# A change to a kernel

A Trainium2 kernel in raw Bass for eight cores. Each change is traced through the code before it is run; then its result is given, and at the end why.

## The inputs

From the reference program:

~~~python
kernel_name = 'mk_adj_resnorm_d1_adj_256_132656'
_drawn_inputs = setup_inputs
def setup_inputs(seed: int = 0):
    np.random.seed(seed)
    _w = jnp.asarray
    def _rec_inputs():
        import jax
        import jax.numpy as jnp
        _gk = jax.random.key(seed)
        x = -0.0005207 + 1.001 * jax.random.normal(jax.random.fold_in(_gk, 1), (8192, 256), jnp.float32)
        _w = (1.0 + jnp.arange(8192, dtype=jnp.float32)) ** -0.5
        _w = _w / _w.mean()
        _pij = jnp.clip(0.000488281 * _w[:, None] * _w[None, :], 0.0, 1.0)
        _a = jax.random.uniform(jax.random.fold_in(_gk, 2), (8192, 8192)) < _pij
        adj = _a.astype(jnp.int32)
        return x, adj
    x, adj = _rec_inputs()
    def _L0_gnn_setup():
        import jax, jax.numpy as jnp
        import numpy as np
        N, IN_DIM, OUT_DIM = (8192, 256, 256)
        NEG_INF = -1000000000.0
        key = jax.random.key(seed)
        k1, k2, k3, k4 = jax.random.split(key, 4)
        X = jax.random.normal(k1, (N, IN_DIM), dtype=jnp.float32)
        A = jax.random.randint(k2, (N, N), 0, 2).astype(jnp.int32)
        W_fc = jax.random.normal(k3, (IN_DIM, OUT_DIM), dtype=jnp.float32) * (1.0 / np.sqrt(IN_DIM))
        b_fc = jnp.zeros((OUT_DIM,), dtype=jnp.float32)
        w_att = jax.random.normal(k4, (2 * OUT_DIM,), dtype=jnp.float32) * (1.0 / np.sqrt(2 * OUT_DIM))
        b_att = jnp.zeros((), dtype=jnp.float32)
        return {'X': X, 'A': A, 'W_fc': W_fc, 'b_fc': b_fc, 'w_att': w_att, 'b_att': b_att}
    _L0_gnn_all = _L0_gnn_setup()
    _L0_gnn_in = {k: v for k, v in _L0_gnn_all.items() if k in ('W_fc', 'b_fc', 'w_att', 'b_att', )}
    del _L0_gnn_all
    return {
        "x": x,
        "adj": adj,
        "L0_gnn_W_fc": _L0_gnn_in["W_fc"],
        "L0_gnn_b_fc": _L0_gnn_in["b_fc"],
        "L0_gnn_w_att": _L0_gnn_in["w_att"],
        "L0_gnn_b_att": _L0_gnn_in["b_att"],
    }
def setup_inputs(seed=0):
    import zlib
    import numpy as np
    out = dict(_drawn_inputs(seed))
    spreads = {'L0_gnn_b_fc': (0.0, 0.1)}
    factors = {}
    for name, (base, spread) in spreads.items():
        noise = np.random.default_rng([zlib.crc32(name.encode()), seed]).standard_normal(out[name].shape)
        drawn = base * np.exp(spread * noise) if base else spread * noise
        out[name] = jnp.asarray(drawn.astype(out[name].dtype))
    for name, factor in factors.items():
        out[name] = (out[name] * factor).astype(out[name].dtype)
    return out
~~~

## The kernel

This version passes the check below.

~~~python
from contextlib import ExitStack, contextmanager
from math import e as EULER, log
import numpy as np
import concourse.bass as bass
from concourse import mybir
F32 = mybir.dt.float32
F16 = mybir.dt.float16
BF16 = mybir.dt.bfloat16
I32 = mybir.dt.int32
ALU = mybir.AluOpType
ACT = mybir.ActivationFunctionType
AX = mybir.AxisListType
CORES = 8
P = 128
N = 8192
D = 256
KD = D // P
ATT = 2 * KD
WT_COLS = tuple(ATT + k * (D + 1) for k in range(KD + 1))
E1 = D + 1
GS = E1 + 1
ROWS = N // CORES
HALVES = 2
IT = ROWS // HALVES // P
RT = HALVES * IT
HW = IT * P
JT = 4
NB = N // P // JT
NT = NB * JT
CW = JT * HW
XW = JT * D
SIDE = 384
SEG_BLOCKS = (1, 1, 2, 3, 3, 3, 3)
SEGS = len(SEG_BLOCKS)
SEG_START = tuple(sum(SEG_BLOCKS[:s]) for s in range(SEGS + 1))
LAST_BLOCKS = 3
TRANSPOSE_STEP, PROJECT_STEP = 1, 3
RAW, MSK, GR = 5, 6, 4
CHUNKS = [(b, h) for b in range(NB - LAST_BLOCKS) for h in range(HALVES)]
CHUNKS += [(b, h) for h in range(HALVES) for b in range(NB - LAST_BLOCKS, NB)]
NCH = len(CHUNKS)
AT = {c: n for n, c in enumerate(CHUNKS)}
OPENED = {AT[(b, 0)]: b for b in range(NB)}
PARTS = 2
WARM_UP, WARM_ON, WARM_LAST = 23, 24, 24
SOURCE_SLOT, BIAS_SLOT, SUM_SLOT, FOLD_SLOT, GUARD_SLOT = 6, 19, 9, 25, 27
ROW_LOADS_AFTER = 15
CONSTANTS = 12
EPS = 1e-5
NEG_INF = -1.0e9
SCALE = 2.0 ** 10
TINY = 2.0 ** -60
RANGE_MAX, SCORE_MAX, W_MAX, VAR_MAX = 8.0, 1024.0, 2.0, 1.0e30
G_MAX, G_MIN, G_SRC, G_W, G_CONST, G_RANGE, G_ROWS = range(7)
GUARDS = G_ROWS + RT
def segment_of(b):
    return max(s for s in range(SEGS) if SEG_START[s] <= b)
def score_slot(q):
    s = segment_of(q)
    first, slots = AT[(SEG_START[s - 1], 0)], 2 * SEG_BLOCKS[s - 1]
    return first + max(0, slots - 3 - (SEG_START[s + 1] - 1 - q))
def top_slot(s):
    return score_slot(SEG_START[s + 1] - 1)
SPREAD_AT = (None, 1, 3, 6, 12, 18, 24)
SPREAD_BANK = (0, 0, 1, 4, 5, 6, 7)
SPREADS = {n: s for s, n in enumerate(SPREAD_AT) if s}
TOTAL_PIECES = ((6, 0, SIDE - E1), (7, SIDE - E1, 2 * (SIDE - E1)), (5, 2 * (SIDE - E1), D))
SCORED_IN = {n: [q for q in range(1, NB) if score_slot(q) == n] for n in range(NCH)}
TOP_STARTS = {top_slot(s): s for s in range(1, SEGS)}
def build(nc, x_nodes, adjT, WT, W_b, out):
    with ExitStack() as ctx:
        def sb(name, shape, dt=F32):
            return ctx.enter_context(nc.sbuf_tensor(name, shape, dt))
        def sem(name):
            return ctx.enter_context(nc.semaphore(name))
        x_all = sb("x_all", [P, NT, D])
        G = sb("G", [P, GR * JT, 2, GS], F16)
        raw = sb("raw", [P, RAW, CW], I32)
        mask = sb("mask", [P, MSK, CW], F16)
        xb = sb("xb", [P, RT, D])
        y = sb("y", [P, RT, D])
        Zf = sb("Zf", [P, IT, E1 + 3])
        ZT = sb("ZT", [P, 2, D])
        row_consts = sb("row_consts", [P, KD * D + D + 1])
        att_WT = sb("att_WT", [P, ATT + KD * (D + 1)])
        wcol = sb("wcol", [P, 2 * KD, P])
        wd = sb("wd", [P, D + 1])
        ws = sb("ws", [P, D + 1])
        ones = sb("ones", [P, P])
        ident = sb("ident", [P, P])
        diag = sb("diag", [P, P])
        junk_dve = sb("junk_dve", [P, 2, D], BF16)
        junk_src = sb("junk_src", [P, 2, D], BF16)
        xsum = sb("xsum", [P, JT, D])
        prior = sb("prior", [P, E1])
        s_dst = sb("s_dst", [P, NT])
        s_src = sb("s_src", [P, RT])
        e = sb("e", [P, NT])
        top_part = sb("top_part", [P, SEGS])
        top = sb("top", [P, SEGS])
        shift = sb("shift", [P, 1])
        above = sb("above", [P, NT])
        euler = sb("euler", [P, JT])
        top_drop = sb("top_drop", [P, SEGS])
        rescale = sb("rescale", [P, SEGS])
        guard = sb("guard", [P, G_ROWS])
        limit = sb("limit", [P, G_ROWS])
        within = sb("within", [P, GUARDS])
        held = sb("held", [P, 1])
        wtop = sb("wtop", [P, 4])
        flag = sb("flag", [P, 1], I32)
        rden = sb("rden", [P, RT])
        stats = sb("stats", [P, RT, 6])
        mv = sb("mv", [P, RT, 2])
        var = sb("var", [P, RT])
        rstd = sb("rstd", [P, RT])
        shift_out = sb("shift_out", [P, RT])
        mhalf = sb("mhalf", [P, 1])
        warm = sb("warm", [P, 1])
        warm16 = sb("warm16", [P, P], F16)
        step_bias = sb("step_bias", [P, 1])
        banks = ctx.enter_context(nc.psum_tensor("banks", [P, 8, 512], F32))
        Wsb = row_consts[:, 0:KD * D].rearrange("p (k d) -> p k d", k=KD)
        bx, batt = row_consts[:, KD * D:KD * D + D], row_consts[:, KD * D + D:KD * D + D + 1]
        wt_in = [sem("wt_in0"), sem("wt_in1")]
        consts_in = sem("consts_in")
        raw0_in = [sem("raw0_in0"), sem("raw0_in1")]
        x_in = [sem(f"x_in{b}") for b in range(NB)]
        raw_in = [sem(f"raw_in{s}") for s in range(RAW)]
        warm_set, const_set, ident_set = sem("warm_set"), sem("const_set"), sem("ident_set")
        wcol_set, wvec_mm, wvec_set = sem("wcol_set"), sem("wvec_mm"), sem("wvec_set")
        score_set, src_set = sem("score_set"), sem("src_set")
        top_part_set, diag_set, top_mm, top_set = sem("top_part_set"), sem("diag_set"), sem("top_mm"), sem("top_set")
        shift_set, above_set, drop_set = sem("shift_set"), sem("above_set"), sem("drop_set")
        e_set, rescale_set = sem("e_set"), sem("rescale_set")
        den_hi_set, den_set, hi_set, g_set = sem("den_hi_set"), sem("den_set"), sem("hi_set"), sem("g_set")
        mask0_set, mask_set = sem("mask0_set"), sem("mask_set")
        mm_done, tile_done = sem("mm_done"), sem("tile_done")
        rescaled = [sem("rescaled0"), sem("rescaled1")]
        xsum_set, fold_set, prior_mm, prior_set = sem("xsum_set"), sem("fold_set"), sem("prior_mm"), sem("prior_set")
        xb_set, guard_set, checked = sem("xb_set"), sem("guard_set"), sem("checked")
        held_set, held_mm, flag_set, stored = sem("held_set"), sem("held_mm"), sem("flag_set"), sem("stored")
        class Finish:
            def __init__(self, path):
                self.zf_set, self.rden_set = sem(path + "_zf_set"), sem(path + "_rden_set")
                self.zt_mm, self.zt_set, self.y_mm = sem(path + "_zt_mm"), sem(path + "_zt_set"), sem(path + "_y_mm")
                self.y_set, self.stats_set, self.mv_set = sem(path + "_y_set"), sem(path + "_stats_set"), sem(path + "_mv_set")
                self.var_set, self.rstd_set, self.shift_set = sem(path + "_var_set"), sem(path + "_rstd_set"), sem(path + "_shift_set")
                self.out_dve, self.out_act = sem(path + "_out_dve"), sem(path + "_out_act")
        fast, slow = Finish("fast"), Finish("slow")
        gen_step, gen_raw_used = sem("gen_step"), sem("gen_raw_used")
        gen_raw_in = [sem("gen_raw_in0"), sem("gen_raw_in1")]
        gen_src_mm, gen_max, gen_diff, gen_p = sem("gen_src_mm"), sem("gen_max"), sem("gen_diff"), sem("gen_p")
        gen_mm, gen_diag_set, gen_top_set, gen_stored = sem("gen_mm"), sem("gen_diag_set"), sem("gen_top_set"), sem("gen_stored")
        def mask_made(n, part=PARTS - 1):
            return mask_set, (n - 1) * PARTS + part + 1
        def raw_there(n):
            return raw_in[n % RAW], 16 * (n // RAW + (n % RAW > 0))
        def mask_part(part):
            return slice(part * CW // PARTS, (part + 1) * CW // PARTS)
        def bank(r):
            return banks[:, r, :]
        def side(r):
            return banks[:, r, SIDE:SIDE + P]
        def g_slot(b):
            return G[:, b % GR * JT:(b % GR + 1) * JT, :, :]
        def block_done(b):
            return AT[(b, 1)] + 1
        gen_f32 = mask[:, :, :].rearrange("p s w -> p (s w)").bitcast(F32)
        gen_on, gen_score, gen_diffs = (gen_f32[:, k * CW:(k + 1) * CW] for k in range(3))
        gen_probs = raw[:, 2, :].bitcast(F32)
        gen_src = xsum[:, :, :].rearrange("p t d -> p (t d)")
        gen_rows = G[:, :, :, :].rearrange("p t k c -> p (t k c)").bitcast(F32)
        gen_top, gen_peak = gen_rows[:, 0:HW], gen_rows[:, HW:2 * HW]
        gen_diag = Zf[:, :, :].rearrange("p t c -> p (t c)")[:, 0:HW]
        def transpose_sums(pe, f, r):
            pe.wait_ge(f.zf_set, r + 1)
            for k in range(KD):
                last = nc.tensor.transpose(bank(r)[:, k * P:(k + 1) * P], Zf[:, r % IT, k * P:(k + 1) * P], ident[:, :])
            last.then_inc(f.zt_mm, 1)
        def transposed(act, f, r):
            act.wait_ge(f.zt_mm, r + 1)
            if r >= 2:
                act.wait_ge(f.y_mm, r - 1)
            nc.scalar.activation(ZT[:, r % 2, :], bank(r)[:, 0:D], ACT.Copy).then_inc(f.zt_set, 1)
        def y_bank(r):
            return bank(r)[:, D:2 * D]
        def project(pe, f, r):
            pe.wait_ge(f.zt_set, r + 1)
            for k in range(KD):
                last = nc.tensor.matmul(y_bank(r), ZT[:, r % 2, k * P:(k + 1) * P], Wsb[:, k, :], start=(k == 0), stop=(k == KD - 1))
            last.then_inc(f.y_mm, 1)
        def reciprocal(dve, f, r):
            dve.wait_ge(f.zf_set, r + 1)
            nc.vector.reciprocal(rden[:, r:r + 1], Zf[:, r % IT, D:E1]).then_inc(f.rden_set, 1)
        def residual(dve, f, r):
            dve.wait_ge(f.y_mm, r + 1)
            dve.wait_ge(f.rden_set, r + 1)
            nc.vector.scalar_tensor_tensor(out=y[:, r, :], in0=y_bank(r), scalar=rden[:, r:r + 1],
                                           in1=xb[:, r, :], op0=ALU.mult, op1=ALU.add).then_inc(f.y_set, 1)
        def moments(dve, f, r):
            dve.wait_ge(f.y_set, r + 1)
            nc.vector.bn_stats(stats[:, r, :], y[:, r, :]).then_inc(f.stats_set, 1)
        def deviation(dve, f, r):
            dve.wait_ge(f.stats_set, r + 1)
            nc.vector.bn_aggr(mv[:, r, :], stats[:, r, :]).then_inc(f.mv_set, 1)
        def end_of(dve, f, r):
            residual(dve, f, r)
            moments(dve, f, r)
            deviation(dve, f, r)
        def inverse_deviation(pool, f, r):
            pool.wait_ge(f.mv_set, r + 1)
            nc.gpsimd.tensor_scalar(var[:, r:r + 1], mv[:, r, 1:2], EPS, None, ALU.add).then_inc(f.var_set, 1)
            pool.wait_ge(f.var_set, r + 1)
            nc.gpsimd.tensor_tensor(rstd[:, r:r + 1], var[:, r:r + 1], mhalf[:, :], ALU.pow).then_inc(f.rstd_set, 1)
        def on_act(r):
            return IT <= r < RT - 1
        def mean_shift(pool, f, r):
            pool.wait_ge(f.rstd_set, r + 1)
            nc.gpsimd.tensor_scalar(shift_out[:, r:r + 1], mv[:, r, 0:1], rstd[:, r:r + 1], -1.0, ALU.mult, ALU.mult)\
              .then_inc(f.shift_set, 1)
        def normalise_act(act, f, r):
            act.wait_ge(f.shift_set, r - IT + 1)
            nc.scalar.activation(y[:, r, :], y[:, r, :], ACT.Identity, bias=shift_out[:, r:r + 1],
                                 scale=rstd[:, r:r + 1]).then_inc(f.out_act, 1)
        def normalise_dve(dve, f, r):
            dve.wait_ge(f.rstd_set, r + 1)
            nc.vector.tensor_scalar(y[:, r, :], y[:, r, :], mv[:, r, 0:1], rstd[:, r:r + 1],
                                    ALU.subtract, ALU.mult).then_inc(f.out_dve, 1)
        def store(sp, f, r0, r1, done):
            on_dve = sum(not on_act(r) for r in range(r1))
            if any(not on_act(r) for r in range(r0, r1)):
                sp.wait_ge(f.out_dve, on_dve)
            if r1 > on_dve and any(on_act(r) for r in range(r0, r1)):
                sp.wait_ge(f.out_act, r1 - on_dve)
            sp.dma_start(out[:, r0 * D:r1 * D], y[:, r0:r1, :].rearrange("p r d -> p (r d)")).then_inc(done, 16)
        block = ctx.enter_context(nc.Block())
        @contextmanager
        def general_path(engine, ahead, name):
            again = engine.value_load(flag[0:1, 0:1], min_val=0, max_val=1)
            engine.br_cond(again == 0, name, block.end_bb).branch_hint(ahead)
            with nc.body(name, valid_engines=[engine.engine]):
                yield
                engine.br(block.end_bb)
        @block.sync
        def _(sp):
            ahead = sp.mark_branch_hint_location()
            def load_nodes(q):
                sp.dma_start(x_all[:, q * JT:(q + 1) * JT, :], x_nodes[q].rearrange("p (t d) -> p t d", t=JT))\
                  .then_inc(x_in[q], 16)
            for k, (c0, c1) in enumerate(((0, WT_COLS[1]), (WT_COLS[1], WT_COLS[2]))):
                sp.dma_start(att_WT[:, c0:c1], WT[:, c0:c1]).then_inc(wt_in[k], 16)
            for n, (b, h) in enumerate(CHUNKS):
                if n:
                    for q in SCORED_IN[n]:
                        load_nodes(q)
                if n == RAW:
                    sp.wait_ge(mask0_set, JT)
                elif n > RAW:
                    sp.wait_ge(*mask_made(n - RAW))
                if n == 0:
                    for part in range(2):
                        at = slice(part * CW // 2, (part + 1) * CW // 2)
                        sp.dma_start(raw[:, 0, at], adjT[b, h, :, at]).then_inc(raw0_in[part], 16)
                    for q in SCORED_IN[0]:
                        load_nodes(q)
                else:
                    sp.dma_start(raw[:, n % RAW, :], adjT[b, h]).then_inc(raw_in[n % RAW], 16)
                if n == ROW_LOADS_AFTER:
                    sp.dma_start(row_consts[:, :], W_b).then_inc(consts_in, 16)
            store(sp, fast, 0, IT, stored)
            store(sp, fast, IT, RT - 2, stored)
            store(sp, fast, RT - 2, RT - 1, stored)
            store(sp, fast, RT - 1, RT, stored)
            sp.wait_ge(flag_set, 1)
            sp.wait_ge(stored, 16 * 4)
            with general_path(sp, ahead, "general_sp"):
                for h in range(HALVES):
                    for step in range(2 * NB):
                        n = 2 * NB * h + step
                        if n >= 2:
                            sp.wait_ge(gen_raw_used, n - 1)
                        sp.dma_start(raw[:, n % 2, :], adjT[step % NB, h]).then_inc(gen_raw_in[n % 2], 16)
                store(sp, slow, 0, RT, gen_stored)
                sp.wait_ge(gen_stored, 16)
        @block.gpsimd
        def _(pool):
            ahead = pool.mark_branch_hint_location()
            nc.gpsimd.memset(ones[:, :], 1.0).then_inc(const_set, 1)
            nc.gpsimd.memset(ident[:, :], 0.0).then_inc(const_set, 1)
            pool.wait_ge(const_set, 2)
            nc.gpsimd.affine_select(out=ident[:, :], in_=ident[:, :], compare_op=ALU.not_equal, fill=1.0,
                                    base=0, pattern=[[-1, P]], channel_multiplier=1).then_inc(ident_set, 1)
            nc.gpsimd.memset(step_bias[:, :], -100.0).then_inc(const_set, 1)
            nc.gpsimd.memset(euler[:, :], EULER).then_inc(const_set, 1)
            nc.gpsimd.memset(mhalf[:, :], -0.5).then_inc(const_set, 1)
            nc.gpsimd.memset(prior[:, D:E1], N * TINY).then_inc(const_set, 1)
            for column, bound in ((G_MAX, SCORE_MAX), (G_MIN, SCORE_MAX), (G_SRC, SCORE_MAX),
                                  (G_W, W_MAX), (G_CONST, SCORE_MAX), (G_RANGE, RANGE_MAX)):
                nc.gpsimd.memset(limit[:, column:column + 1], bound).then_inc(const_set, 1)
            pool.wait_ge(const_set, CONSTANTS)
            for s in range(1, SEGS):
                pool.wait_ge(drop_set, s)
                nc.gpsimd.tensor_tensor(rescale[:, s:s + 1], euler[:, 0:1], top_drop[:, s:s + 1], ALU.pow)\
                  .then_inc(rescale_set, 1)
                pool.wait_ge(above_set, s)
                for b in range(SEG_START[s], SEG_START[s + 1]):
                    of_block = slice(b * JT, (b + 1) * JT)
                    nc.gpsimd.tensor_tensor(e[:, of_block], euler[:, :], above[:, of_block], ALU.pow).then_inc(e_set, 1)
            for r in range(RT):
                inverse_deviation(pool, fast, r)
                if on_act(r):
                    mean_shift(pool, fast, r)
            pool.wait_ge(flag_set, 1)
            with general_path(pool, ahead, "general_pool"):
                for h in range(HALVES):
                    pool.wait_ge(gen_top_set, h + 1)
                    nc.gpsimd.partition_all_reduce(gen_peak, gen_top, P, bass.bass_isa.ReduceOp.max).then_inc(gen_max, 1)
                    for r in range(h * IT, (h + 1) * IT):
                        inverse_deviation(pool, slow, r)
                        if on_act(r):
                            mean_shift(pool, slow, r)
        @block.scalar
        def _(act):
            ahead = act.mark_branch_hint_location()
            def exponentials():
                act.wait_ge(shift_set, 1)
                nc.scalar.activation(e[:, 0:JT], s_dst[:, 0:JT], ACT.Exp, bias=shift[:, 0:1]).then_inc(e_set, 1)
            def high(b):
                act.wait_ge(x_in[b], 16)
                act.wait_ge(e_set, b + 1)
                if b >= GR:
                    act.wait_ge(mm_done, block_done(b - GR))
                for t in range(JT):
                    j = b * JT + t
                    nc.scalar.activation(g_slot(b)[:, t, 0, 0:D], x_all[:, j, :], ACT.Copy, scale=e[:, j:j + 1])\
                      .then_inc(hi_set, 1)
            def rescale_high(s):
                act.wait_ge(rescale_set, s)
                act.wait_ge(mm_done, block_done(SEG_START[s] - 1))
                for r in range(IT, RT):
                    nc.scalar.activation(bank(r)[:, 0:E1], bank(r)[:, 0:E1], ACT.Copy, scale=rescale[:, s:s + 1])\
                      .then_inc(rescaled[1], 1)
            def to_mask(n):
                act.wait_ge(*raw_there(n))
                if n >= MSK:
                    act.wait_ge(mm_done, n - MSK + 1)
                for part in range(PARTS):
                    at = mask_part(part)
                    nc.scalar.activation(mask[:, n % MSK, at], raw[:, n % RAW, at], ACT.Sigmoid, bias=step_bias[:, 0:1],
                                         scale=200.0).then_inc(mask_set, 1)
            act.dma_start(x_all[:, 0:JT, :], x_nodes[0].rearrange("p (t d) -> p t d", t=JT)).then_inc(x_in[0], 16)
            act.wait_ge(const_set, CONSTANTS)
            nc.scalar.activation(warm[:, :], step_bias[:, :], ACT.Exp)
            exponentials()
            high(0)
            for n, (b, h) in enumerate(CHUNKS):
                if n:
                    to_mask(n)
                if n in OPENED and b and b in SEG_START:
                    rescale_high(segment_of(b))
                if n + 1 in OPENED:
                    high(OPENED[n + 1])
                if n == NCH - 2:
                    for r in range(2):
                        transposed(act, fast, r)
            for r in range(2, RT):
                transposed(act, fast, r)
            for r in range(IT, RT - 1):
                normalise_act(act, fast, r)
            act.wait_ge(flag_set, 1)
            with general_path(act, ahead, "general_act"):
                for n in range(HALVES * NB):
                    act.wait_ge(gen_diff, n + 1)
                    if n:
                        act.wait_ge(gen_mm, n)
                    nc.scalar.activation(gen_probs, gen_diffs, ACT.Exp).then_inc(gen_p, 1)
                    if n % NB == NB - 1:
                        rows = range(n // NB * IT, (n // NB + 1) * IT)
                        for r in rows:
                            transposed(act, slow, r)
                        for r in rows:
                            if on_act(r):
                                normalise_act(act, slow, r)
        @block.vector
        def _(dve):
            ahead = dve.mark_branch_hint_location()
            def scores(q):
                dve.wait_ge(x_in[q], 16)
                if q:
                    dve.wait_ge(wvec_set, 1)
                    vector = wd[:, 0:D]
                else:
                    dve.wait_ge(wvec_mm, 1)
                    vector = bank(6)[:, 0:D]
                for t in range(q * JT, (q + 1) * JT):
                    if t >= 2:
                        dve.wait_ge(score_set, t - 1)
                    nc.vector.tensor_tensor_reduce(out=junk_dve[:, t % 2, :], in0=x_all[:, t, :], in1=vector, scale=1.0,
                                                   scalar=0.0, op0=ALU.mult, op1=ALU.add,
                                                   accum_out=s_dst[:, t:t + 1]).then_inc(score_set, 1)
            def start_top(s):
                dve.wait_ge(score_set, SEG_START[s + 1] * JT)
                nc.vector.tensor_reduce(top_part[:, s:s + 1], s_dst[:, 0:SEG_START[s + 1] * JT], AX.X, ALU.max).then_inc(top_part_set, 1)
                dve.wait_ge(top_part_set, s + 1)
                if s:
                    dve.wait_ge(top_mm, s)
                else:
                    dve.wait_ge(ident_set, 1)
                nc.vector.tensor_scalar(diag[:, :], ident[:, :], top_part[:, s:s + 1], None, ALU.mult).then_inc(diag_set, 1)
            def finish_top(s):
                dve.wait_ge(top_mm, s + 1)
                nc.vector.tensor_reduce(top[:, s:s + 1], side(SPREAD_BANK[s]), AX.X, ALU.max).then_inc(top_set, 1)
                dve.wait_ge(top_set, s + 1)
                if s == 0:
                    nc.vector.tensor_scalar(shift[:, 0:1], top[:, 0:1], -1.0, log(SCALE), ALU.mult, ALU.add).then_inc(shift_set, 1)
                    return
                tiles = slice(SEG_START[s] * JT, SEG_START[s + 1] * JT)
                nc.vector.tensor_tensor(top_drop[:, s:s + 1], top[:, s - 1:s], top[:, s:s + 1], ALU.subtract).then_inc(drop_set, 1)
                nc.vector.tensor_scalar(above[:, tiles], s_dst[:, tiles], top[:, s:s + 1], log(SCALE), ALU.subtract, ALU.add)\
                  .then_inc(above_set, 1)
            def low(b):
                g, tiles = g_slot(b), slice(b * JT, (b + 1) * JT)
                dve.wait_ge(e_set, b + 1)
                if b >= GR:
                    dve.wait_ge(mm_done, block_done(b - GR))
                nc.vector.tensor_copy(g[:, :, 0, D], e[:, tiles]).then_inc(den_hi_set, 1)
                dve.wait_ge(den_hi_set, b + 1)
                nc.vector.tensor_tensor(g[:, :, 1, D], e[:, tiles], g[:, :, 0, D], ALU.subtract).then_inc(den_set, 1)
                for t in range(JT):
                    j = b * JT + t
                    dve.wait_ge(hi_set, j + 1)
                    nc.vector.scalar_tensor_tensor(out=g[:, t, 1, 0:D], in0=x_all[:, j, :], scalar=e[:, j:j + 1],
                                                   in1=g[:, t, 0, 0:D], op0=ALU.mult, op1=ALU.subtract).then_inc(g_set, 1)
            def rescale_low(s):
                dve.wait_ge(rescale_set, s)
                dve.wait_ge(mm_done, AT[(SEG_START[s] - 1, 0)] + 1)
                for r in range(IT):
                    nc.vector.tensor_scalar(bank(r)[:, 0:E1], bank(r)[:, 0:E1], rescale[:, s:s + 1], None, ALU.mult)\
                      .then_inc(rescaled[0], 1)
            def source_score(r):
                if r == 0:
                    dve.wait_ge(wvec_set, 2)
                if r >= 2:
                    dve.wait_ge(src_set, r - 1)
                nc.vector.tensor_tensor_reduce(out=junk_src[:, r % 2, :], in0=x_all[:, r, :], in1=ws[:, 0:D], scale=1.0,
                                               scalar=0.0, op0=ALU.mult, op1=ALU.add,
                                               accum_out=s_src[:, r:r + 1]).then_inc(src_set, 1)
            def add_block(q):
                if q == 1:
                    first = x_all[:, 0:JT, :]
                else:
                    dve.wait_ge(xsum_set, q - 1)
                    first = xsum[:, :, :]
                nc.vector.tensor_tensor(xsum[:, :, :], first, x_all[:, q * JT:(q + 1) * JT, :], ALU.add).then_inc(xsum_set, 1)
            def fold():
                dve.wait_ge(xsum_set, NB - 1)
                nc.vector.tensor_tensor(xsum[:, 0:2, :], xsum[:, 0:2, :], xsum[:, 2:4, :], ALU.add).then_inc(xsum_set, 1)
                dve.wait_ge(xsum_set, NB)
                nc.vector.tensor_tensor(xsum[:, 0, :], xsum[:, 0, :], xsum[:, 1, :], ALU.add).then_inc(fold_set, 1)
            def keep_prior():
                dve.wait_ge(prior_mm, 1)
                for r, c0, c1 in TOTAL_PIECES:
                    nc.vector.tensor_scalar(prior[:, c0:c1], bank(r)[:, E1:E1 + c1 - c0], TINY, None, ALU.mult).then_inc(prior_set, 1)
            def guard_parts():
                dve.wait_ge(top_set, SEGS)
                nc.vector.tensor_copy(guard[:, G_MAX:G_MAX + 1], top[:, SEGS - 1:SEGS]).then_inc(guard_set, 1)
                nc.vector.tensor_reduce(guard[:, G_MIN:G_MIN + 1], s_dst[:, :], AX.X, ALU.min, negate=True).then_inc(guard_set, 1)
                dve.wait_ge(src_set, RT)
                nc.vector.tensor_reduce(guard[:, G_SRC:G_SRC + 1], s_src[:, :], AX.X, ALU.max,
                                        apply_absolute_value=True).then_inc(guard_set, 1)
                dve.wait_ge(consts_in, 16)
                nc.vector.tensor_reduce(guard[:, G_W:G_W + 1], row_consts[:, 0:KD * D], AX.X,
                                        ALU.max, apply_absolute_value=True).then_inc(guard_set, 1)
                for c, value in enumerate((wd[:, D:D + 1], ws[:, D:D + 1], batt)):
                    nc.vector.tensor_copy(wtop[:, c:c + 1], value).then_inc(checked, 1)
                dve.wait_ge(checked, 3)
                nc.vector.tensor_reduce(guard[:, G_CONST:G_CONST + 1], wtop[:, 0:3], AX.X, ALU.max,
                                        apply_absolute_value=True).then_inc(guard_set, 1)
                dve.wait_ge(guard_set, 5)
                nc.vector.tensor_tensor(guard[:, G_RANGE:G_RANGE + 1], guard[:, G_MAX:G_MAX + 1], guard[:, G_MIN:G_MIN + 1],
                                        ALU.add).then_inc(guard_set, 1)
                dve.wait_ge(guard_set, 6)
                nc.vector.tensor_tensor(within[:, 0:G_ROWS], guard[:, 0:G_ROWS], limit[:, 0:G_ROWS], ALU.is_le).then_inc(checked, 1)
            def rows_held():
                dve.wait_ge(fast.mv_set, RT)
                nc.vector.tensor_scalar(within[:, G_ROWS:GUARDS], mv[:, :, 1], VAR_MAX, None, ALU.is_le).then_inc(checked, 1)
                dve.wait_ge(checked, 5)
                nc.vector.tensor_reduce(held[:, :], within[:, :], AX.X, ALU.min).then_inc(held_set, 1)
            def raise_flag():
                dve.wait_ge(held_mm, 1)
                nc.vector.tensor_scalar(flag[:, :], bank(0)[:, 0:1], P - 0.5, None, ALU.is_ge).then_inc(flag_set, 1)
            def sums(r):
                dve.wait_ge(tile_done, r + 1)
                if r >= IT:
                    dve.wait_ge(fast.zt_mm, r - IT + 1)
                    dve.wait_ge(fast.rden_set, r - IT + 1)
                nc.vector.tensor_tensor(Zf[:, r % IT, 0:E1], prior[:, :], bank(r)[:, 0:E1], ALU.add).then_inc(fast.zf_set, 1)
            nc.vector.memset(warm16[:, :], 0.0).then_inc(warm_set, 1)
            dve.wait_ge(const_set, 1)
            dve.wait_ge(wt_in[0], 16)
            for c in range(ATT):
                nc.vector.tensor_scalar(wcol[:, c, :], ones[:, :], att_WT[:, c:c + 1], None, ALU.mult).then_inc(wcol_set, 1)
            scores(0)
            start_top(0)
            finish_top(0)
            for t in range(JT):
                dve.wait_ge(raw0_in[t // 2], 16)
                at = slice(t * HW, (t + 1) * HW)
                nc.vector.tensor_scalar(mask[:, 0, at], raw[:, 0, at], 0, None, ALU.is_gt).then_inc(mask0_set, 1)
            low(0)
            nc.vector.tensor_copy(wd[:, :], bank(6)[:, 0:D + 1]).then_inc(wvec_set, 1)
            dve.wait_ge(wvec_mm, 2)
            nc.vector.tensor_copy(ws[:, :], bank(7)[:, 0:D + 1]).then_inc(wvec_set, 1)
            for n, (b, h) in enumerate(CHUNKS):
                if n in SPREADS:
                    finish_top(SPREADS[n])
                if n + 1 in OPENED:
                    after = OPENED[n + 1]
                    if after in SEG_START:
                        rescale_low(segment_of(after))
                    low(after)
                for q in SCORED_IN[n]:
                    scores(q)
                if n in TOP_STARTS:
                    start_top(TOP_STARTS[n])
                if 0 <= n - SOURCE_SLOT < RT:
                    source_score(n - SOURCE_SLOT)
                if n == BIAS_SLOT:
                    dve.wait_ge(consts_in, 16)
                if 0 <= n - BIAS_SLOT < RT:
                    r = n - BIAS_SLOT
                    nc.vector.tensor_tensor(xb[:, r, :], x_all[:, r, :], bx, ALU.add).then_inc(xb_set, 1)
                if 1 <= n - SUM_SLOT < NB:
                    add_block(n - SUM_SLOT)
                if n == GUARD_SLOT:
                    guard_parts()
                if n == FOLD_SLOT:
                    fold()
                if n == FOLD_SLOT + 2:
                    keep_prior()
            dve.wait_ge(prior_set, len(TOTAL_PIECES))
            dve.wait_ge(const_set, CONSTANTS)
            for r in range(IT):
                sums(r)
                reciprocal(dve, fast, r)
            dve.wait_ge(xb_set, RT)
            for r in range(IT):
                end_of(dve, fast, r)
                if r:
                    normalise_dve(dve, fast, r - 1)
            for r in range(IT, RT):
                sums(r)
                reciprocal(dve, fast, r)
                if r == IT:
                    normalise_dve(dve, fast, IT - 1)
                if r >= IT + 2:
                    end_of(dve, fast, r - 2)
            end_of(dve, fast, RT - 2)
            end_of(dve, fast, RT - 1)
            rows_held()
            normalise_dve(dve, fast, RT - 1)
            raise_flag()
            dve.wait_ge(flag_set, 1)
            with general_path(dve, ahead, "general_dve"):
                done = [0]
                def step(instruction):
                    done[0] += 1
                    instruction.then_inc(gen_step, 1)
                    dve.wait_ge(gen_step, done[0])
                def tile(ap, t):
                    return ap[:, t * HW:(t + 1) * HW]
                step(nc.vector.tensor_scalar(s_src[:, :], s_src[:, :], ws[:, D:D + 1], None, ALU.add))
                step(nc.vector.tensor_scalar(s_dst[:, :], s_dst[:, :], wd[:, D:D + 1], None, ALU.add))
                for h in range(HALVES):
                    if h:
                        dve.wait_ge(slow.zt_mm, IT)
                        dve.wait_ge(slow.rden_set, IT)
                    for t in range(IT):
                        step(nc.vector.tensor_scalar(gen_diag[:, t * P:(t + 1) * P], ident[:, :],
                                                     s_src[:, h * IT + t:h * IT + t + 1], None, ALU.mult))
                    dve.sem_inc(gen_diag_set, 1)
                    dve.wait_ge(gen_src_mm, h + 1)
                    step(nc.vector.tensor_copy(gen_src[:, 0:HW], bank(7)))
                    for s in range(2 * NB):
                        b, n = s % NB, 2 * NB * h + s
                        dve.wait_ge(gen_raw_in[n % 2], 16 * (n // 2 + 1))
                        step(nc.vector.tensor_scalar(gen_on, raw[:, n % 2, :], 0.0, None, ALU.is_gt))
                        dve.sem_inc(gen_raw_used, 1)
                        for t in range(JT):
                            step(nc.vector.tensor_scalar(tile(gen_score, t), gen_src[:, 0:HW],
                                                         s_dst[:, b * JT + t:b * JT + t + 1], batt, ALU.add, ALU.add))
                        step(nc.vector.tensor_tensor(gen_score, gen_score, gen_on, ALU.mult))
                        step(nc.vector.tensor_scalar(gen_on, gen_on, 1.0, -NEG_INF, ALU.subtract, ALU.mult))
                        if s > NB:
                            dve.wait_ge(gen_p, NB * h + b)
                        step(nc.vector.tensor_tensor(gen_diffs, gen_score, gen_on, ALU.add))
                        if s == NB:
                            dve.sem_inc(gen_top_set, 1)
                            dve.wait_ge(gen_max, h + 1)
                        for t in range(JT):
                            if s == 0 and t == 0:
                                step(nc.vector.tensor_copy(gen_top, tile(gen_diffs, t)))
                            elif s < NB:
                                step(nc.vector.tensor_tensor(gen_top, gen_top, tile(gen_diffs, t), ALU.max))
                            else:
                                step(nc.vector.tensor_tensor(tile(gen_diffs, t), tile(gen_diffs, t), gen_peak, ALU.subtract))
                        if s >= NB:
                            dve.sem_inc(gen_diff, 1)
                    dve.wait_ge(gen_mm, NB * (h + 1))
                    for r in range(h * IT, (h + 1) * IT):
                        step(nc.vector.tensor_copy(Zf[:, r % IT, 0:D], bank(r % IT)[:, 0:D]))
                        nc.vector.tensor_copy(Zf[:, r % IT, D:E1], bank(IT + r % IT)[:, 0:1]).then_inc(slow.zf_set, 1)
                        reciprocal(dve, slow, r)
                    for r in range(h * IT, (h + 1) * IT):
                        end_of(dve, slow, r)
                        if not on_act(r):
                            normalise_dve(dve, slow, r)
        @block.tensor
        def _(pe):
            ahead = pe.mark_branch_hint_location()
            def warm_up(count):
                for _ in range(count):
                    nc.tensor.matmul(bank(5)[:, 0:P], warm16[:, :], warm16[:, :], start=True, stop=True)
            def broadcast_top(s):
                pe.wait_ge(diag_set, s + 1)
                nc.tensor.matmul(side(SPREAD_BANK[s]), ones[:, :], diag[:, :], start=(s == 0), stop=True, skip_group_check=True).then_inc(top_mm, 1)
            def total_nodes():
                pe.wait_ge(fold_set, 1)
                pe.wait_ge(rescaled[1], IT * (SEGS - 1))
                for r, c0, c1 in TOTAL_PIECES:
                    last = nc.tensor.matmul(bank(r)[:, E1:E1 + c1 - c0], ones[:, :], xsum[:, 0, c0:c1], start=False, stop=True, skip_group_check=True)
                last.then_inc(prior_mm, 1)
            def product(n, t, i, part):
                b, h = CHUNKS[n]
                at = t * HW + i * P
                return nc.tensor.matmul(bank(h * IT + i)[:, 0:E1], mask[:, n % MSK, at:at + P], g_slot(b)[:, t, part, 0:E1],
                                        start=(b == 0 and t == 0 and part == 0),
                                        stop=(b + 1 in SEG_START and t == JT - 1 and part == 1), skip_group_check=True)
            def first_products():
                for t in range(JT):
                    pe.wait_ge(mask0_set, t + 1)
                    for part, (column_set, part_set) in enumerate(((den_hi_set, hi_set), (den_set, g_set))):
                        pe.wait_ge(column_set, 1)
                        pe.wait_ge(part_set, t + 1)
                        for i in range(IT):
                            last = product(0, t, i, part)
                last.then_inc(mm_done, 1)
            def products(n):
                b, h = CHUNKS[n]
                s = segment_of(b)
                opens, last_block = b == SEG_START[s], b == NB - 1
                if n == 1:
                    pe.wait_ge(wvec_set, 2)
                if n - 1 in SPREADS:
                    pe.wait_ge(top_set, SPREADS[n - 1] + 1)
                if n == AT[(NB - LAST_BLOCKS, HALVES - 1)]:
                    pe.wait_ge(prior_set, len(TOTAL_PIECES))
                if h == 0:
                    pe.wait_ge(den_set, b + 1)
                pairs = [(t, i) for t in range(JT) for i in range(IT)]
                if last_block:
                    half = JT // 2
                    pairs = [(t, i) for t in range(half) for i in range(IT)] + [(t, i) for i in range(IT) for t in range(half, JT)]
                for t, i in pairs:
                    if h == 0 and (i == 0 or last_block):
                        pe.wait_ge(g_set, b * JT + t + 1)
                    if i == 0 and t % (JT // PARTS) == 0:
                        pe.wait_ge(*mask_made(n, t * PARTS // JT))
                    if opens and s and t == 0:
                        pe.wait_ge(rescaled[h], IT * (s - 1) + i + 1)
                    for part in range(2):
                        last = product(n, t, i, part)
                    if last_block and t == JT - 1:
                        last.then_inc(tile_done, 1)
                        if h == HALVES - 1:
                            between_tiles(i)
                    if n >= NCH - LAST_BLOCKS and i == IT - 1 and not last_block:
                        between_chunks(JT * (n - (NCH - LAST_BLOCKS)) + t)
                if not last_block:
                    last.then_inc(mm_done, 1)
            def between_chunks(step):
                if step == 0:
                    pe.wait_ge(consts_in, 16)
                if 0 <= step - PROJECT_STEP < IT:
                    project(pe, fast, step - PROJECT_STEP)
                if 0 <= step - TRANSPOSE_STEP < IT:
                    transpose_sums(pe, fast, step - TRANSPOSE_STEP)
            def between_tiles(i):
                if i >= 1:
                    transpose_sums(pe, fast, IT + i - 1)
                if i >= 2:
                    project(pe, fast, IT + i - 2)
            pe.wait_ge(warm_set, 1)
            warm_up(WARM_UP)
            for k in range(2 * KD):
                pe.wait_ge(wcol_set, k + 1)
                pe.wait_ge(wt_in[k % KD], 16)
                last = nc.tensor.matmul(bank(6 + k // KD)[:, 0:D + 1], wcol[:, k, :],
                                        att_WT[:, WT_COLS[k % KD]:WT_COLS[k % KD + 1]], start=(k % KD == 0), stop=(k % KD == KD - 1))
                if k % KD == KD - 1:
                    last.then_inc(wvec_mm, 1)
            warm_up(WARM_ON)
            broadcast_top(0)
            warm_up(WARM_LAST)
            pe.wait_ge(top_set, 1)
            first_products()
            for n in range(1, NCH):
                if n in SPREADS:
                    broadcast_top(SPREADS[n])
                if n == FOLD_SLOT + 2:
                    total_nodes()
                products(n)
            transpose_sums(pe, fast, RT - 1)
            for r in range(RT - 2, RT):
                project(pe, fast, r)
            pe.wait_ge(held_set, 1)
            nc.tensor.matmul(bank(0)[:, 0:1], ones[:, :], held[:, :], start=True, stop=True).then_inc(held_mm, 1)
            pe.wait_ge(flag_set, 1)
            with general_path(pe, ahead, "general_pe"):
                for h in range(HALVES):
                    pe.wait_ge(gen_diag_set, h + 1)
                    if h:
                        pe.wait_ge(slow.y_set, IT)
                    nc.tensor.matmul(bank(7), ones[:, :], gen_diag, start=True, stop=True).then_inc(gen_src_mm, 1)
                    for b in range(NB):
                        n = NB * h + b
                        pe.wait_ge(gen_p, n + 1)
                        for t in range(JT):
                            for i in range(IT):
                                at = t * HW + i * P
                                lhs = gen_probs[:, at:at + P]
                                nc.tensor.matmul(bank(i)[:, 0:D], lhs, x_all[:, b * JT + t, :],
                                                 start=(b == 0 and t == 0), stop=(b == NB - 1 and t == JT - 1))
                                last = nc.tensor.matmul(bank(IT + i)[:, 0:1], lhs, ones[:, 0:1],
                                                        start=(b == 0 and t == 0), stop=(b == NB - 1 and t == JT - 1))
                        last.then_inc(gen_mm, 1)
                    for r in range(h * IT, (h + 1) * IT):
                        transpose_sums(pe, slow, r)
                        if r % IT:
                            project(pe, slow, r - 1)
                    project(pe, slow, (h + 1) * IT - 1)
def kernel(**inputs):
    import concourse.bacc as bacc
    from concourse.bass_utils import run_bass_kernel_spmd
    x = np.ascontiguousarray(inputs["x"])
    adj = np.asarray(inputs["adj"])
    W = np.ascontiguousarray(inputs["L0_gnn_W_fc"])
    b_fc = np.asarray(inputs["L0_gnn_b_fc"])
    w_att = np.asarray(inputs["L0_gnn_w_att"])
    WT = np.concatenate([W.T.reshape(KD, P, D), b_fc.reshape(KD, P, 1)], axis=2)
    att = w_att.reshape(2, KD, P)[::-1].reshape(ATT, P).T
    shared = {
        "WT": np.ascontiguousarray(np.concatenate([att, WT.transpose(1, 0, 2).reshape(P, KD * (D + 1))], axis=1)),
        "W_b": np.ascontiguousarray(np.concatenate(
            [W.reshape(KD, P, D).transpose(1, 0, 2).reshape(P, KD * D), np.repeat(b_fc.reshape(1, D), P, axis=0),
             np.repeat(np.asarray(inputs["L0_gnn_b_att"]).reshape(1, 1), P, axis=0)], axis=1)),
    }
    per_core = []
    for c in range(CORES):
        rows = slice(c * ROWS, (c + 1) * ROWS)
        nodes = np.roll(x, -c * ROWS, axis=0).reshape(NB, JT, P, D)
        edges = np.roll(adj[rows], -c * ROWS, axis=1).reshape(HALVES, HW, NB, JT, P)
        own = {
            "x_nodes": np.ascontiguousarray(nodes.transpose(0, 2, 1, 3)).reshape(NB, P, XW),
            "adjT": np.ascontiguousarray(edges.transpose(2, 0, 4, 3, 1)).reshape(NB, HALVES, P, CW),
        }
        per_core.append({**shared, **own})
    nc = bacc.Bacc("TRN2", target_bir_lowering=False, num_devices=1)
    names = ["x_nodes", "adjT", "WT", "W_b"]
    args = [nc.dram_tensor(f"in_{k}", per_core[0][k].shape, mybir.dt.from_np(per_core[0][k].dtype),
                           kind="ExternalInput").ap() for k in names]
    out = nc.dram_tensor("out", (P, RT * D), F32, kind="ExternalOutput").ap()
    build(nc, *args, out)
    r = run_bass_kernel_spmd(nc, [{f"in_{k}": m[k] for k in names} for m in per_core], core_ids=list(range(CORES)))
    return np.concatenate([r.results[c]["out"].reshape(P, RT, D).transpose(1, 0, 2).reshape(ROWS, D)
                           for c in range(CORES)])
~~~

## The check

Each version is built for the chip and then run in the instruction-level simulator with its race detector on. The run must end, and the outputs must be finite and agree with the reference within bounds. A version can fail by a data race, a semaphore race, a deadlock, NaN or inf, wrong values, a read of memory that it has not written, or a refusal by the build. The simulator fills memory that was never written with NaN and refuses most reads of bytes that still belong to an earlier tile. The race detector takes semaphore waits and drains, with what follows from them, as order. Queue order serves between TensorE's matmuls and transposes, except in the row-tile case below; on another engine it does not order a compute instruction's write after an earlier compute instruction's read, whatever the distance. It also counts as data races, when nothing orders them, two engines on one PSUM bank and 32-partition quadrant, reads included; two matmuls from different row tiles of one tiling mode into one bank and quadrant; and two Pool instructions in which different Q7 cores both read or both write the same 16 partitions, the cores being counted from each operand's start partition. A wait on an engine's compute instruction covers its earlier compute instructions. Most reads of SBUF or PSUM bytes last written under another tensor's name are refused, padding included.

## Change 1, to the kernel above

~~~diff
--- before.py
+++ after.py
@@ -30,7 +30,7 @@
 CW = JT * HW
 XW = JT * D
 SIDE = 384
-SEG_BLOCKS = (1, 1, 2, 3, 3, 3, 3)
+SEG_BLOCKS = (1, 1, 2, 2, 2, 2, 3, 3)
 SEGS = len(SEG_BLOCKS)
 SEG_START = tuple(sum(SEG_BLOCKS[:s]) for s in range(SEGS + 1))
 LAST_BLOCKS = 3
@@ -58,11 +58,11 @@
 def score_slot(q):
     s = segment_of(q)
     first, slots = AT[(SEG_START[s - 1], 0)], 2 * SEG_BLOCKS[s - 1]
-    return first + max(0, slots - 3 - (SEG_START[s + 1] - 1 - q))
+    return first + max(0, slots - 3 - (s == SEGS - 1) - (SEG_START[s + 1] - 1 - q))
 def top_slot(s):
     return score_slot(SEG_START[s + 1] - 1)
-SPREAD_AT = (None, 1, 3, 6, 12, 18, 24)
-SPREAD_BANK = (0, 0, 1, 4, 5, 6, 7)
+SPREAD_AT = (None, 1, 3, 6, 10, 14, 18, 23)
+SPREAD_BANK = (0, 0, 1, 4, 5, 6, 7, 2)
 SPREADS = {n: s for s, n in enumerate(SPREAD_AT) if s}
 TOTAL_PIECES = ((6, 0, SIDE - E1), (7, SIDE - E1, 2 * (SIDE - E1)), (5, 2 * (SIDE - E1), D))
 SCORED_IN = {n: [q for q in range(1, NB) if score_slot(q) == n] for n in range(NCH)}
~~~

### Trace

1. The hunks.
 - `SEG_BLOCKS` goes from seven segments to eight, so `SEGS` = 8 and `SEG_START` = 0,1,2,4,6,8,10,13,16. It resizes `top_part`, `top`, `top_drop` and `rescale`, and moves the rescales.
 - `score_slot` starts the last segment one slot earlier; this moves the `x_in` loads, `scores` and `start_top`.
 - `SPREAD_AT` and `SPREAD_BANK` get eight entries; the new spread 7 is at n=23 in bank 2, columns 384–511.

2. Slots by hand. Chunk n is (n//2, n%2) up to n=25; then 26–28 are blocks 13–15 of h=0, and 29–31 those of h=1. `score_slot`: q=1→0; 2,3→2; 4→4, 5→5; 6→8, 7→9; 8→12, 9→13; 10,11→16, 12→17; 13→20, 14→21, 15→22. So `TOP_STARTS` is 0,2,5,9,13,17,22 and `SPREAD_AT` is 1,3,6,10,14,18,23, each one later. The q order ascends, so `score_set` still counts tiles in order; `start_top(7)` waits for 64 in slot 22, after `scores(15)` there.

3. Does each spread precede its rescale? `rescale_low(s)` runs at n=1,3,7,11,15,19,25, at or after the spread; where equal (1 and 3), `finish_top` stands first in the loop. Pool needs `drop_set` and `above_set` s, and `low`/`high` of the opening block wait `e_set`, available from that `finish_top`. No cycle appears.

4. Can PE and Vector meet in a spread bank? Spreads 3–6 are at even n, h=0, banks 0–3 for products, while their sides are in banks 4–7. Spread 7 is at n=23, chunk (11,1), products in banks 4–7, side in bank 2. The next chunk waits `top_set` through `if n - 1 in SPREADS`, before any product; for n=24 that is `top_set` ≥ 8. That keeps PE out of bank 2 during `finish_top(7)`.

5. Does Vector touch bank 2 while PE writes spread 7? `rescale_low(6)` was awaited by `products(20)` through `rescaled[0]` 21–24. `rescale_low(7)` waits `mm_done` 25 and follows `finish_top(7)`, which waits `top_mm` 8. Its columns 0–256 do not overlap the side. Chunk 26 waits `rescaled[0]` 25–28.

6. Scalar against the sides in banks 4–7. Spread 4 (bank 5, n=10) follows `products(9)`, which waits `rescaled[1]` for segment 3. `rescale_high(4)` waits `mm_done` 12, and chunk 11 starts only after `top_set` 5. Spread 5 lies likewise between `products(13)` and `mm_done` 16, spread 6 between `products(17)` and `mm_done` 20. Spread 3 follows `products(5)`, and `rescale_high(3)` waits `mm_done` 8. All are separated.

7. Does spread 7, with `start=False`, add onto stale data? The Trainium skill's PSUM page says a first matmul clears the written-bits of the whole bank over its quadrants, and that a later one overwrites where the bit is clear. Chunk 0's product with `start` true clears bank 2; later products set columns 0–256 only. Columns 384–511 are therefore overwritten, over all 128 partitions. Banks 4–7 get the same clearing from chunk 1. `TOTAL_PIECES` uses columns 257–383, clear of the sides.

8. `total_nodes` at n=27 waits `rescaled[1]` ≥ 28, that is 4×7. `rescale_high` runs for s=1..7; the last is in Scalar's iteration 26, needing `mm_done` 26 from chunk 25. It is reachable, and exactly met.

9. Are nodes present for `add_block(q)` at n=q+9? Vector waited `x_in[q]` in `scores`: 15 in 22 against 24, 12 in 17 against 21, 13 in 20 against 22. Loads are issued at the same n ahead of the `mask_made(n - RAW)` wait, so Vector does not wait on its own later work.

10. Diagonal reuse: `start_top(7)` waits `top_mm` 7, so `diag` has been read by spread 6. `guard_parts` in slot 27 reads `top[:, SEGS - 1:SEGS]` after `top_set` 8, issued in slot 23.

11. Values. The maximum is cumulative (`s_dst[:, 0:SEG_START[s + 1] * JT]`), so exponentials stay at or below 1024, and each rescale brings old sums to the new top. `stop` falls on blocks 0,1,3,5,7,9,12,15, before each rescale. Four tensors grow by four bytes per partition; the rest is unchanged.

12. Weighing: no fault was met. The riskiest new access is `finish_top(7)` reading bank 2, closed by the `top_set` wait ahead of chunk 24 and by the h=1 chunk at n=23. A pass is expected.

Verdict before the run: it passes the check (chance of passing: 93 in 100).

### Result

The version passed the check. It also gave the right result on a Trainium2 chip.

## Why change 1 passed

A near version deadlocked:

~~~text
DeadlockException: Deadlock detected!
simulate(): machine quiescent with 55 timeline(s) still parked — deadlock:
  core 0 I-130: parked on SemWait { wait: SyncWait { sync_type: semaphore, id: 148, ant_name: Some("mask_set"), wait_mode: sem_ge_imm, wait_value: Some(52), wait_reg: None }, receive_overhead_ns: 0 }
  core 0 I-1342: parked on SemWait { wait: SyncWait { sync_type: semaphore, id: 136, ant_name: Some("top_mm"), wait_mode: sem_ge_imm, wait_value: Some(8), wait_reg: None }, receive_overhead_ns: 7 }
[cut]
~~~

From that version to this one:

~~~diff
--- before.py
+++ after.py
@@ -59,5 +59,5 @@
     s = segment_of(q)
     first, slots = AT[(SEG_START[s - 1], 0)], 2 * SEG_BLOCKS[s - 1]
-    return first + max(0, slots - 3 - (SEG_START[s + 1] - 1 - q))
+    return first + max(0, slots - 3 - (s == SEGS - 1) - (SEG_START[s + 1] - 1 - q))
 def top_slot(s):
     return score_slot(SEG_START[s + 1] - 1)
~~~

The place that could most easily break is the last segment's order on Vector. In each slot of the chunk loop, `finish_top(SPREADS[n])` stands before `start_top(TOP_STARTS[n])`, and `finish_top(s)` begins with `dve.wait_ge(top_mm, s + 1)`. So `top_slot(s)` must be smaller than `SPREAD_AT[s]`. This rule comes from the code.

For segment 7, `first` is 20 and `slots` is 6. The term `(s == SEGS - 1)` gives blocks 13, 14 and 15 slots 20, 21 and 22. `start_top(7)` runs in slot 22 and raises `diag_set` to 8. PE's `broadcast_top(7)` before chunk 23 can then raise `top_mm` to 8, and `finish_top(7)` in slot 23 is served.

Without that term the slots are 21, 22 and 23. Vector meets `finish_top(7)` in slot 23 before its own `start_top(7)`, and PE waits for `diag_set` 8. The message shows `top_mm` wanted at 8. The parked `mask_set` 52 is likely the sync queue's wait before loading chunk 31: Scalar's `high(13)` at the end of slot 25 needs `e_set` 14, which hangs on `finish_top(7)`, so mask 26 is never made. The message does not name the engines.

The trace in hindsight. The forecast was right. Step 2 decided it: it worked out top starts 0, 2, 5, 9, 13, 17, 22 against spreads 1, 3, 6, 10, 14, 18, 23, each one slot later. Step 3 then found no cycle. Step 12 named the bank 2 read as the riskiest access, while the near run broke on the slot order that step 2 had closed. The run also bears out step 8: the wait for `rescaled[1]` at 28 was met; that the count is exactly 28 follows from the code.

To carry over. When segment sizes or spread slots change in a kernel where one engine starts and finishes an exchange with another, compute for every segment the slot of the start and of the finish, and check which stands first in the loop body where the two slots are equal.
